# A change to a kernel

A Trainium2 kernel in Tile for eight cores. Each change is traced through the code before it is run; then its result is given, and at the end why.

## The inputs

From the reference program:

~~~python
kernel_name = 'mk_adj_resnorm_d2_adj_r2_b7542e'
~~~

The reference program's inputs, by name, type and shape, before any split over the cores:

~~~text
x: bfloat16 [8192, 128]
adj: bfloat16 [8192, 8192]
L0_gnn_weight: bfloat16 [128, 128]
L1_gnn_W_msg: bfloat16 [128, 128]
L1_gnn_b_msg: bfloat16 [128]
L1_gnn_W_ih: bfloat16 [384, 128]
L1_gnn_W_hh: bfloat16 [384, 128]
L1_gnn_b_ih: bfloat16 [384]
L1_gnn_b_hh: bfloat16 [384]
~~~

## The kernel

This version passes the check below.

~~~python
import concourse.bass as bass
import concourse.tile as tile
from concourse import mybir
from concourse.masks import make_identity
BF = mybir.dt.bfloat16
F32 = mybir.dt.float32
U32 = mybir.dt.uint32
ALU = mybir.AluOpType
ACTF = mybir.ActivationFunctionType
ENG = mybir.EngineType
N = 8192
NB = 8
P = 128
CA = 6
ORDER = [0, 4, 1, 5, 2, 6, 3, 7]
def input_shard_spec():
    return {
        "x": (("core_a", "core_b", "hbm"), None),
        "adj": (("core_a", "core_b", "hbm"), None),
    }
def kernel(tc, ins, outs):
    nc = tc.nc
    x, adj = ins["x"], ins["adj"]
    out = outs[0]
    groups = [list(range(8))]
    with (
        tc.tile_pool(name="big", bufs=1) as big,
        tc.tile_pool(name="cst", bufs=1) as cst,
        tc.tile_pool(name="sm", bufs=4) as sm,
    ):
        AT = big.tile([P, 32, 1024, 2], BF, name="AT")
        ATu = AT[:].rearrange("p a i e -> p a (i e)").bitcast(U32)
        DSP = [big.tile([P, 8, 2, P], BF, name=f"DSP{k}") for k in range(4)]
        X1 = [big.tile([P, 8, P], BF, name=f"X1_{b}") for b in range(NB)]
        def DS(b):
            k, e = divmod(b, 2)
            return DSP[k][:, :, e, :]
        with tc.collective(
            replica_groups=groups,
            shared_outs=[t[:] for t in DSP + X1],
            sems=21,
        ) as cc:
            stage_cm = tc.tile_pool(name="stage", bufs=5)
            stage = stage_cm.__enter__()
            stages = {}
            av = adj[:, :].rearrange(
                "(s k r e) (c z l) -> s k e z r c l", s=4, k=4, e=2, c=8, z=4
            )
            def load(b, s):
                k, e = divmod(b, 2)
                st = stage.tile([P, 2048], BF, name="st")
                for g in range(4):
                    nc.sync.dma_start(
                        out=st[32 * g : 32 * g + 32, :].rearrange("p (c l) -> p c l", c=8),
                        in_=av[s, k, e, g],
                    )
                stages[(b, s)] = st
            for s in range(4):
                load(0, s)
            xo = cst.tile([P, NB, P], BF, name="xo")
            for g in range(4):
                nc.scalar.dma_start(
                    out=xo[32 * g : 32 * g + 32, :, :].rearrange("p (k e) f -> p k (e f)", e=2),
                    in_=x[g * 256 : (g + 1) * 256, :].rearrange("(k q e) f -> q k (e f)", k=4, e=2),
                )
            w0 = cst.tile([P, P], BF, name="w0")
            nc.gpsimd.dma_start(out=w0[:], in_=ins["L0_gnn_weight"][:, :])
            ident = cst.tile([P, P], BF, name="ident")
            make_identity(nc, ident[:])
            ones = cst.tile([P, 1], BF, name="ones")
            nc.gpsimd.memset(ones[:], 1.0)
            mhalf = cst.tile([P, 1], F32, name="mhalf")
            nc.gpsimd.memset(mhalf[:], -0.5)
            epsl = cst.tile([P, 1], F32, name="epsl")
            nc.gpsimd.memset(epsl[:], 1e-5)
            epsd = cst.tile([P, 1], F32, name="epsd")
            nc.gpsimd.memset(epsd[:], 1e-6)
            zer = cst.tile([P, 512], BF, name="zer")
            nc.gpsimd.memset(zer[:], 0.0)
            sel = cst.tile([P, 4, P], F32, name="sel")
            nc.gpsimd.memset(sel[:], 0.0)
            wr = cst.tile([P, 7, P], BF, name="wr")
            nc.gpsimd.dma_start(out=wr[:, 0, :], in_=ins["L1_gnn_W_msg"][:, :])
            nc.gpsimd.dma_start(
                out=wr[:, 1:4, :], in_=ins["L1_gnn_W_ih"][:, :].rearrange("(t g) f -> g t f", t=3)
            )
            nc.gpsimd.dma_start(
                out=wr[:, 4:7, :], in_=ins["L1_gnn_W_hh"][:, :].rearrange("(t g) f -> g t f", t=3)
            )
            br = cst.tile([P, 7], BF, name="br")
            with nc.allow_non_contiguous_dma(reason="small bias vectors"):
                nc.gpsimd.dma_start(
                    out=br[:, 0:1], in_=ins["L1_gnn_b_msg"][:].rearrange("(g o) -> g o", o=1)
                )
                nc.gpsimd.dma_start(
                    out=br[:, 1:4], in_=ins["L1_gnn_b_ih"][:].rearrange("(t g) -> g t", t=3)
                )
                nc.gpsimd.dma_start(
                    out=br[:, 4:7], in_=ins["L1_gnn_b_hh"][:].rearrange("(t g) -> g t", t=3)
                )
            jj = cst.tile([P, 32], F32, name="jj")
            nc.vector.tensor_reduce(
                out=jj[:], in_=ident[:].rearrange("p (g r) -> p r g", g=4),
                axis=mybir.AxisListType.X, op=ALU.add,
            )
            for s in range(4):
                nc.vector.tensor_copy(out=sel[:, s, 32 * s : 32 * s + 32], in_=jj[:])
            wT = cst.tile([P, 7, P], BF, name="wT")
            S = cst.tile([P, NB, P], BF, name="S")
            dso = cst.tile([P, NB, P], BF, name="dso")
            dv = cst.tile([P, NB], F32, name="dv")
            x1o = cst.tile([P, NB, P], BF, name="x1o")
            pair = cst.tile([P, 2, NB, P], BF, name="pair")
            x1T, oo = pair[:, 0], pair[:, 1]
            junk = pair[:].rearrange("p t b f -> p (t b f)")[:, 0 : CA * 256]
            bias = cst.tile([P, 7], F32, name="bias")
            brz = cst.tile([P, 3], F32, name="brz")
            dummy = cst.tile([P, 1], F32, name="dummy")
            ov = out[:, :].rearrange("(c z k q e) f -> z k q c (e f)", c=8, z=4, k=4, e=2)
            with (
                tc.tile_pool(name="pp", bufs=1, space=bass.MemoryType.PSUM) as pp,
                tc.manual_schedule(engines={ENG.PE, ENG.DVE, ENG.Activation, ENG.Pool}),
            ):
                bk = [pp.tile([P, 512], F32, name=f"bk{i}") for i in range(8)]
                bb = [t[:].bitcast(BF).rearrange("p (b f) -> p b f", f=P) for t in bk]
                def acc(rb):
                    return bk[rb // 4][:, (rb % 4) * P : (rb % 4 + 1) * P]
                nc.scalar.activation(out=dummy[:], in_=epsl[:], func=ACTF.Sqrt)
                for h in range(2):
                    nc.tensor.matmul(
                        bk[h][:], lhsT=zer[:, 0:P], rhs=zer[:],
                        start=True, stop=False, skip_group_check=True,
                    )
                def support_in():
                    xT = stage.tile([P, NB, P], BF, name="xT", bufs=1)
                    for q in range(NB):
                        nc.tensor.transpose(bb[4][:, q, :], xo[:, q, :], ident[:])
                    nc.vector.tensor_copy(out=xT[:], in_=bb[4])
                    for q in range(NB):
                        nc.tensor.matmul(
                            bk[5 + q // 4][:, (q % 4) * P : (q % 4 + 1) * P],
                            lhsT=xT[:, q, :], rhs=w0[:],
                            start=(q % 4 == 0), stop=(q % 4 == 3), skip_group_check=True,
                        )
                def support_out():
                    for h, op in enumerate([nc.scalar.copy, nc.vector.tensor_copy]):
                        op(out=S[:, 4 * h : 4 * h + 4, :].rearrange("p b f -> p (b f)"), in_=bk[5 + h][:])
                def weights_in():
                    for w in range(7):
                        nc.tensor.transpose(bb[4][:, w, :], wr[:, w, :], ident[:])
                def weights_out():
                    nc.vector.tensor_copy(out=wT[:], in_=bb[4][:, 0:7, :])
                    nc.gpsimd.tensor_copy(out=bias[:], in_=br[:])
                    nc.gpsimd.tensor_tensor(
                        out=brz[:, 0:2], in0=bias[:, 1:3], in1=bias[:, 4:6], op=ALU.add
                    )
                    nc.gpsimd.tensor_scalar(
                        out=brz[:, 2:3], in0=brz[:, 1:2], scalar1=-1.0, scalar2=None, op0=ALU.mult
                    )
                def ATs(ck, e, b):
                    return AT[:, ck, b * P : (b + 1) * P, e]
                def mm(rb, jb):
                    k, e = divmod(jb, 2)
                    for R in range(8):
                        nc.tensor.matmul(
                            acc(rb), lhsT=ATs(R * 4 + k, e, rb), rhs=DS(jb)[:, R, :],
                            start=False, stop=(jb == NB - 1 and R == 7), skip_group_check=True,
                        )
                def loop(b):
                    nc.tensor.matmul(
                        acc(b), lhsT=ident[:], rhs=dso[:, b, :],
                        start=False, stop=False, skip_group_check=True,
                    )
                def scale(b):
                    last = b == NB - 1
                    dg = bk[2 + b % 2][:, b // 2 : b // 2 + 1]
                    dd = sm.tile([P, 1], F32, name="dd")
                    nc.scalar.activation(out=dd[:], in_=dg, func=ACTF.Identity, bias=epsd[:])
                    nc.gpsimd.tensor_tensor(out=dv[:, b : b + 1], in0=dd[:], in1=mhalf[:], op=ALU.pow)
                    eng = nc.vector if last else nc.gpsimd
                    eng.tensor_scalar(
                        out=dso[:, b, :], in0=S[:, b, :], scalar1=dv[:, b : b + 1], scalar2=None,
                        op0=ALU.mult,
                    )
                    cc.remote_dma_broadcast_einops(
                        DS(b), dso[:, b, :], remote_sem=cc.sems[b], repeat="R p f -> S p R f"
                    )
                    cc.wait_inc(cc.sems[b], 16, acquire=[DS(b)])
                for b in range(NB):
                    part = sm.tile([P, 4], F32, name="part")
                    for s in range(4):
                        if b:
                            load(b, s)
                        i0 = b * P + 32 * s
                        st = stages[(b, s)]
                        nc.vector.transpose(
                            out=ATu[:, :, i0 : i0 + 32],
                            in_=st[:].bitcast(U32).rearrange("p (a q) -> p a q", a=32),
                        )
                        nc.scalar.activation(
                            out=junk, in_=st[:, 0 : CA * 256], func=ACTF.Copy,
                            accum_out=part[:, s : s + 1],
                        )
                        if b == 0 and s == 1:
                            support_in()
                        if b == 0 and s == 2:
                            support_out()
                        if b == 1 and s == 1:
                            weights_out()
                        if b and s == 0:
                            scale(b - 1)
                    dg = bk[2 + b % 2][:, b // 2 : b // 2 + 1]
                    for s in range(4):
                        nc.tensor.matmul(
                            dg, lhsT=sel[:, s, :], rhs=part[:, s : s + 1],
                            start=(s == 0), stop=False, skip_group_check=True,
                        )
                    for t in range(8 * CA, 64):
                        nc.tensor.matmul(
                            dg, lhsT=ATs(t // 2, t % 2, b), rhs=ones[:],
                            start=False, stop=(t == 63), skip_group_check=True,
                        )
                    if b == 0:
                        weights_in()
                    else:
                        for jb in range(b - 1):
                            mm(b, jb)
                        for rb in range(b + 1):
                            mm(rb, b - 1)
                        loop(b - 1)
                scale(NB - 1)
                loop(NB - 1)
                def finish0(rb, mv, y, sd):
                    rs = sm.tile([P, 1], F32, name="rs")
                    nc.vector.reciprocal(out=rs[:], in_=sd[:])
                    nc.vector.tensor_scalar(
                        out=x1o[:, rb, :], in0=y[:], scalar1=mv[:, 0:1], scalar2=rs[:],
                        op0=ALU.subtract, op1=ALU.mult,
                    )
                    cc.remote_dma_broadcast_einops(
                        X1[rb][:], x1o[:, rb, :], remote_sem=cc.sems[8 + rb], repeat="R p f -> S p R f"
                    )
                    cc.wait_inc(cc.sems[8 + rb], 16, acquire=[X1[rb][:]])
                held = None
                for rb in ORDER:
                    mm(rb, NB - 1)
                    y = sm.tile([P, P], F32, name="y")
                    nc.vector.scalar_tensor_tensor(
                        out=y[:], in0=acc(rb), scalar=dv[:, rb : rb + 1],
                        in1=xo[:, rb, :], op0=ALU.mult, op1=ALU.add,
                    )
                    if held:
                        finish0(*held)
                    st6 = sm.tile([P, 6], F32, name="st6")
                    nc.vector.bn_stats(out=st6[:], in_=y[:])
                    mv = sm.tile([P, 2], F32, name="mv")
                    nc.vector.bn_aggr(out=mv[:], in_=st6[:])
                    sd = sm.tile([P, 1], F32, name="sd")
                    nc.scalar.activation(out=sd[:], in_=mv[:, 1:2], func=ACTF.Sqrt, bias=epsl[:])
                    held = (rb, mv, y, sd)
                finish0(*held)
                nc.scalar.activation(out=dummy[:], in_=epsl[:], func=ACTF.Sigmoid)
                stage_cm.__exit__(None, None, None)
                wk_cm = tc.tile_pool(name="wk", bufs=2)
                wk = wk_cm.__enter__()
                def flip(h):
                    for j in range(4):
                        nc.tensor.transpose(bb[6][:, 4 * h + j, :], x1o[:, 4 * h + j, :], ident[:])
                    nc.scalar.copy(out=x1T[:, 4 * h : 4 * h + 4, :], in_=bb[6][:, 4 * h : 4 * h + 4, :])
                pg = [bk[0], bk[1]]
                ph, pn, pm = bk[2], bk[3], bk[7]
                def hidden(b0, nb):
                    w = nb * P
                    xTc = x1T[:, b0 : b0 + nb, :].rearrange("p b f -> p (b f)")
                    for gi in range(2):
                        nc.tensor.matmul(
                            pg[gi][:, 0:w], lhsT=wT[:, 4 + gi, :], rhs=xTc,
                            start=True, stop=False, skip_group_check=True,
                        )
                    nc.tensor.matmul(ph[:, 0:w], lhsT=wT[:, 6, :], rhs=xTc, start=True, stop=True)
                def gru(b0, nb, ag, o, final):
                    w = nb * P
                    c = slice(o * P, o * P + w)
                    b0 = b0 + o
                    pys = [pm, bk[6]][o % 2]
                    xTc = x1T[:, b0 : b0 + nb, :].rearrange("p b f -> p (b f)")
                    agT = wk.tile([P, 512], BF, name="agT")
                    nc.vector.tensor_copy(out=agT[:, 0:w], in_=ag[:, c])
                    yield
                    nc.tensor.matmul(pys[:, 0:w], lhsT=wT[:, 0, :], rhs=agT[:, 0:w], start=True, stop=True)
                    ms = wk.tile([P, 512], BF, name="ms")
                    nc.scalar.activation(out=ms[:, 0:w], in_=pys[:, 0:w], func=ACTF.Relu, bias=bias[:, 0:1])
                    yield
                    for gi in range(2):
                        nc.tensor.matmul(
                            pg[gi][:, c], lhsT=wT[:, 1 + gi, :], rhs=ms[:, 0:w],
                            start=False, stop=True, skip_group_check=True,
                        )
                    nc.tensor.matmul(
                        pn[:, c], lhsT=wT[:, 3, :], rhs=ms[:, 0:w], start=True, stop=True,
                        skip_group_check=True,
                    )
                    gr = wk.tile([P, 512], BF, name="gr")
                    nc.scalar.activation(out=gr[:, 0:w], in_=pg[0][:, c], func=ACTF.Sigmoid, bias=brz[:, 0:1])
                    t1 = wk.tile([P, 512], F32, name="t1")
                    nc.vector.scalar_tensor_tensor(
                        out=t1[:, 0:w], in0=ph[:, c], scalar=bias[:, 6:7], in1=gr[:, 0:w],
                        op0=ALU.add, op1=ALU.mult,
                    )
                    nc.vector.tensor_tensor(out=t1[:, 0:w], in0=t1[:, 0:w], in1=pn[:, c], op=ALU.add)
                    yield
                    gz = wk.tile([P, 512], BF, name="gz")
                    nc.scalar.activation(out=gz[:, 0:w], in_=pg[1][:, c], func=ACTF.Sigmoid, bias=brz[:, 1:2])
                    nn = wk.tile([P, 512], BF, name="nn")
                    nc.scalar.activation(out=nn[:, 0:w], in_=t1[:, 0:w], func=ACTF.Tanh, bias=bias[:, 3:4])
                    xz = wk.tile([P, 512], BF, name="xz")
                    nc.vector.scalar_tensor_tensor(
                        out=xz[:, 0:w], in0=gz[:, 0:w], scalar=1.0, in1=xTc, op0=ALU.add, op1=ALU.mult,
                    )
                    oz = wk.tile([P, 512], BF, name="oz")
                    nc.vector.tensor_scalar(
                        out=oz[:, 0:w], in0=gz[:, 0:w], scalar1=-1.0, scalar2=1.0,
                        op0=ALU.mult, op1=ALU.add,
                    )
                    yield
                    u = wk.tile([P, 512], BF, name="u")
                    nc.vector.tensor_tensor(out=u[:, 0:w], in0=oz[:, 0:w], in1=nn[:, 0:w], op=ALU.mult)
                    if final and o:
                        nc.scalar.activation(out=dummy[:], in_=epsl[:], func=ACTF.Sqrt)
                    py = pys[:].rearrange("p (b f) -> p b f", f=P)
                    yield
                    for j in range(nb):
                        nc.tensor.matmul(
                            py[:, j, :], lhsT=xz[:, j * P : (j + 1) * P], rhs=ident[:],
                            start=(j == 0), stop=False, skip_group_check=True,
                        )
                    for j in range(nb):
                        nc.tensor.matmul(
                            py[:, j, :], lhsT=u[:, j * P : (j + 1) * P], rhs=ident[:],
                            start=False, stop=True, skip_group_check=True,
                        )
                    mv = sm.tile([P, 4, 2], F32, name="mv4")
                    sx = sm.tile([P, 4, 6], F32, name="sx")
                    for j in range(nb):
                        nc.vector.bn_stats(out=sx[:, j, :], in_=py[:, j, :])
                    for j in range(nb):
                        nc.vector.bn_aggr(out=mv[:, j, :], in_=sx[:, j, :])
                    ve = sm.tile([P, 4], F32, name="ve")
                    rs = sm.tile([P, 4], F32, name="rs4")
                    if final:
                        nc.scalar.activation(out=ve[:, 0:nb], in_=mv[:, 0:nb, 1], func=ACTF.Sqrt, bias=epsl[:])
                        yield
                        nc.vector.reciprocal(out=rs[:, 0:nb], in_=ve[:, 0:nb])
                    else:
                        nc.vector.tensor_scalar(
                            out=ve[:, 0:nb], in0=mv[:, 0:nb, 1], scalar1=1e-5, scalar2=None, op0=ALU.add
                        )
                        nc.gpsimd.tensor_tensor(
                            out=rs[:, 0:nb], in0=ve[:, 0:nb], in1=mhalf[:].to_broadcast([P, nb]), op=ALU.pow
                        )
                        yield
                    for j in range(nb):
                        nc.vector.tensor_scalar(
                            out=oo[:, b0 + j, :], in0=py[:, j, :], scalar1=mv[:, j, 0:1],
                            scalar2=rs[:, j : j + 1], op0=ALU.subtract, op1=ALU.mult,
                        )
                    if final:
                        cc.remote_dma_broadcast_einops(
                            DS(b0), oo[:, b0, :], remote_sem=cc.sems[12 + b0], repeat="R p f -> S p R f"
                        )
                        cc.wait_inc(cc.sems[12 + b0], 16, acquire=[DS(b0)])
                        if o:
                            store(b0 // 2, [nc.sync, nc.scalar])
                        return
                    for k in range(b0 // 2, (b0 + nb) // 2):
                        cc.remote_dma_broadcast_einops(
                            DSP[k][:].rearrange("p r e f -> p r (e f)"),
                            oo[:, 2 * k : 2 * k + 2, :].rearrange("p b f -> p (b f)"),
                            remote_sem=cc.sems[16 + k if k < 2 else 20], repeat="R p f -> S p R f",
                        )
                        cc.wait_inc(cc.sems[16 + k if k < 2 else 20], 16, acquire=[DSP[k][:]])
                        store(k, [nc.sync, nc.sync])
                def store(k, eng):
                    for g in range(4):
                        eng[g % 2].dma_start(
                            out=ov[g, k],
                            in_=DSP[k][32 * g : 32 * g + 32, :, :, :].rearrange("p r e f -> p r (e f)"),
                        )
                flip(0)
                run = None
                chunks = [(0, 4), (4, 2), (6, 2)]
                for ci, (b0, nb) in enumerate(chunks):
                    w = nb * P
                    ag = bk[4 + ci % 2]
                    for t, jb in enumerate(ORDER):
                        k, e = divmod(jb, 2)
                        for R in range(8):
                            nc.tensor.matmul(
                                ag[:, 0:w], lhsT=X1[jb][:, R, :],
                                rhs=AT[:, R * 4 + k, b0 * P : b0 * P + w, e],
                                start=(t == 0 and R == 0), stop=(t == NB - 1 and R == 7),
                                skip_group_check=True,
                            )
                        if ci == 0 and t == 3:
                            flip(1)
                        if run:
                            next(run, None)
                        if t == 6:
                            hidden(b0, nb)
                    if run:
                        for _ in run:
                            pass
                    run = gru(b0, nb, ag, 0, False) if ci < 2 else None
                runs = [gru(6, 1, ag, o, True) for o in range(2)]
                while runs:
                    runs = [r for r in runs if next(r, 0) is None]
                wk_cm.__exit__(None, None, None)
~~~

## The check

Each version is built for the chip and then run in the instruction-level simulator with its race detector on. The run must end, and the outputs must be finite and agree with the reference within bounds. A version can fail by a data race, a semaphore race, a deadlock, NaN or inf, wrong values, a read of memory that it has not written, or a refusal by the build. The simulator fills memory that was never written with NaN and refuses most reads of bytes that still belong to an earlier tile. Tile gives a tile its slot at its first write; tiles of one tag take their slots in the order in which the code first writes them, while other ready work may be reordered; a deadlock over slots is found when the kernel is built.

## Change 1, to the kernel above

~~~diff
--- before.py
+++ after.py
@@ -11,8 +11,8 @@
 N = 8192
 NB = 8
 P = 128
-CA = 6
-ORDER = [0, 4, 1, 5, 2, 6, 3, 7]
+CA = 5
+EARLY = [0, 0, 0, 3, 3, 3, 3, 0]
 def input_shard_spec():
     return {
         "x": (("core_a", "core_b", "hbm"), None),
@@ -75,9 +75,9 @@
             nc.gpsimd.memset(epsl[:], 1e-5)
             epsd = cst.tile([P, 1], F32, name="epsd")
             nc.gpsimd.memset(epsd[:], 1e-6)
-            zer = cst.tile([P, 512], BF, name="zer")
+            zer = cst.tile([P, 256], BF, name="zer")
             nc.gpsimd.memset(zer[:], 0.0)
-            sel = cst.tile([P, 4, P], F32, name="sel")
+            sel = cst.tile([P, 4, P], BF, name="sel")
             nc.gpsimd.memset(sel[:], 0.0)
             wr = cst.tile([P, 7, P], BF, name="wr")
             nc.gpsimd.dma_start(out=wr[:, 0, :], in_=ins["L1_gnn_W_msg"][:, :])
@@ -108,7 +108,9 @@
             wT = cst.tile([P, 7, P], BF, name="wT")
             S = cst.tile([P, NB, P], BF, name="S")
             dso = cst.tile([P, NB, P], BF, name="dso")
-            dv = cst.tile([P, NB], F32, name="dv")
+            own = cst.tile([P, NB, 2, P], BF, name="own")
+            sq = cst.tile([P, NB], F32, name="sq")
+            es = cst.tile([P, NB], F32, name="es")
             x1o = cst.tile([P, NB, P], BF, name="x1o")
             pair = cst.tile([P, 2, NB, P], BF, name="pair")
             x1T, oo = pair[:, 0], pair[:, 1]
@@ -124,11 +126,11 @@
                 bk = [pp.tile([P, 512], F32, name=f"bk{i}") for i in range(8)]
                 bb = [t[:].bitcast(BF).rearrange("p (b f) -> p b f", f=P) for t in bk]
                 def acc(rb):
-                    return bk[rb // 4][:, (rb % 4) * P : (rb % 4 + 1) * P]
+                    return bk[rb % 4][:, (rb // 4) * P : (rb // 4 + 1) * P]
                 nc.scalar.activation(out=dummy[:], in_=epsl[:], func=ACTF.Sqrt)
-                for h in range(2):
+                for h in range(4):
                     nc.tensor.matmul(
-                        bk[h][:], lhsT=zer[:, 0:P], rhs=zer[:],
+                        bk[h][:, 0:256], lhsT=zer[:, 0:P], rhs=zer[:],
                         start=True, stop=False, skip_group_check=True,
                     )
                 def support_in():
@@ -167,25 +169,36 @@
                             start=False, stop=(jb == NB - 1 and R == 7), skip_group_check=True,
                         )
                 def loop(b):
-                    nc.tensor.matmul(
-                        acc(b), lhsT=ident[:], rhs=dso[:, b, :],
-                        start=False, stop=False, skip_group_check=True,
-                    )
+                    for h in range(2):
+                        nc.tensor.matmul(
+                            acc(b), lhsT=ident[:], rhs=own[:, b, h, :],
+                            start=False, stop=False, skip_group_check=True,
+                        )
+                def root(b):
+                    dg = bk[7 - b % 2][:, b // 2 : b // 2 + 1]
+                    nc.scalar.activation(out=sq[:, b : b + 1], in_=dg, func=ACTF.Sqrt, bias=epsd[:])
                 def scale(b):
-                    last = b == NB - 1
-                    dg = bk[2 + b % 2][:, b // 2 : b // 2 + 1]
-                    dd = sm.tile([P, 1], F32, name="dd")
-                    nc.scalar.activation(out=dd[:], in_=dg, func=ACTF.Identity, bias=epsd[:])
-                    nc.gpsimd.tensor_tensor(out=dv[:, b : b + 1], in0=dd[:], in1=mhalf[:], op=ALU.pow)
-                    eng = nc.vector if last else nc.gpsimd
-                    eng.tensor_scalar(
-                        out=dso[:, b, :], in0=S[:, b, :], scalar1=dv[:, b : b + 1], scalar2=None,
-                        op0=ALU.mult,
+                    eng = nc.vector if b == NB - 1 else nc.gpsimd
+                    rq = sm.tile([P, 1], F32, name="rq")
+                    nc.vector.reciprocal(out=rq[:], in_=sq[:, b : b + 1])
+                    nc.vector.tensor_scalar(
+                        out=dso[:, b, :], in0=S[:, b, :], scalar1=rq[:], scalar2=None, op0=ALU.mult
                     )
                     cc.remote_dma_broadcast_einops(
                         DS(b), dso[:, b, :], remote_sem=cc.sems[b], repeat="R p f -> S p R f"
                     )
                     cc.wait_inc(cc.sems[b], 16, acquire=[DS(b)])
+                    tt = sm.tile([P, P], F32, name="tt", bufs=2)
+                    eng.tensor_scalar(
+                        out=tt[:], in0=xo[:, b, :], scalar1=sq[:, b : b + 1], scalar2=None, op0=ALU.mult
+                    )
+                    eng.tensor_tensor(out=tt[:], in0=tt[:], in1=dso[:, b, :], op=ALU.add)
+                    eng.tensor_copy(out=own[:, b, 0, :], in_=tt[:])
+                    eng.tensor_tensor(out=own[:, b, 1, :], in0=tt[:], in1=own[:, b, 0, :], op=ALU.subtract)
+                    eng.tensor_scalar(
+                        out=es[:, b : b + 1], in0=sq[:, b : b + 1], scalar1=sq[:, b : b + 1], scalar2=1e-5,
+                        op0=ALU.mult, op1=ALU.mult,
+                    )
                 for b in range(NB):
                     part = sm.tile([P, 4], F32, name="part")
                     for s in range(4):
@@ -201,40 +214,47 @@
                             out=junk, in_=st[:, 0 : CA * 256], func=ACTF.Copy,
                             accum_out=part[:, s : s + 1],
                         )
+                        if b and s == 0:
+                            scale(b - 1)
                         if b == 0 and s == 1:
                             support_in()
                         if b == 0 and s == 2:
                             support_out()
                         if b == 1 and s == 1:
                             weights_out()
-                        if b and s == 0:
-                            scale(b - 1)
-                    dg = bk[2 + b % 2][:, b // 2 : b // 2 + 1]
+                    ph2 = sm.tile([P, 2, 4], BF, name="ph2")
+                    nc.gpsimd.tensor_copy(out=ph2[:, 0, :], in_=part[:])
+                    nc.gpsimd.tensor_tensor(out=ph2[:, 1, :], in0=part[:], in1=ph2[:, 0, :], op=ALU.subtract)
+                    dg = bk[7 - b % 2][:, b // 2 : b // 2 + 1]
+                    for t in range(8 * CA, 64):
+                        nc.tensor.matmul(
+                            dg, lhsT=ATs(t // 2, t % 2, b), rhs=ones[:],
+                            start=(t == 8 * CA), stop=False, skip_group_check=True,
+                        )
                     for s in range(4):
-                        nc.tensor.matmul(
-                            dg, lhsT=sel[:, s, :], rhs=part[:, s : s + 1],
-                            start=(s == 0), stop=False, skip_group_check=True,
-                        )
-                    for t in range(8 * CA, 64):
-                        nc.tensor.matmul(
-                            dg, lhsT=ATs(t // 2, t % 2, b), rhs=ones[:],
-                            start=False, stop=(t == 63), skip_group_check=True,
-                        )
+                        for h in range(2):
+                            nc.tensor.matmul(
+                                dg, lhsT=sel[:, s, :], rhs=ph2[:, h, s : s + 1],
+                                start=False, stop=(s == 3 and h == 1), skip_group_check=True,
+                            )
+                    root(b)
                     if b == 0:
                         weights_in()
                     else:
-                        for jb in range(b - 1):
+                        for rb in range(EARLY[b - 1], b):
+                            mm(rb, b - 1)
+                        for jb in range(b):
                             mm(b, jb)
-                        for rb in range(b + 1):
-                            mm(rb, b - 1)
                         loop(b - 1)
+                    for rb in range(EARLY[b]):
+                        mm(rb, b)
                 scale(NB - 1)
                 loop(NB - 1)
-                def finish0(rb, mv, y, sd):
+                def finish0(rb, mv, sd):
                     rs = sm.tile([P, 1], F32, name="rs")
                     nc.vector.reciprocal(out=rs[:], in_=sd[:])
                     nc.vector.tensor_scalar(
-                        out=x1o[:, rb, :], in0=y[:], scalar1=mv[:, 0:1], scalar2=rs[:],
+                        out=x1o[:, rb, :], in0=acc(rb), scalar1=mv[:, 0:1], scalar2=rs[:],
                         op0=ALU.subtract, op1=ALU.mult,
                     )
                     cc.remote_dma_broadcast_einops(
@@ -242,22 +262,17 @@
                     )
                     cc.wait_inc(cc.sems[8 + rb], 16, acquire=[X1[rb][:]])
                 held = None
-                for rb in ORDER:
+                for rb in range(NB):
                     mm(rb, NB - 1)
-                    y = sm.tile([P, P], F32, name="y")
-                    nc.vector.scalar_tensor_tensor(
-                        out=y[:], in0=acc(rb), scalar=dv[:, rb : rb + 1],
-                        in1=xo[:, rb, :], op0=ALU.mult, op1=ALU.add,
-                    )
+                    st6 = sm.tile([P, 6], F32, name="st6")
+                    nc.vector.bn_stats(out=st6[:], in_=acc(rb))
                     if held:
                         finish0(*held)
-                    st6 = sm.tile([P, 6], F32, name="st6")
-                    nc.vector.bn_stats(out=st6[:], in_=y[:])
                     mv = sm.tile([P, 2], F32, name="mv")
                     nc.vector.bn_aggr(out=mv[:], in_=st6[:])
                     sd = sm.tile([P, 1], F32, name="sd")
-                    nc.scalar.activation(out=sd[:], in_=mv[:, 1:2], func=ACTF.Sqrt, bias=epsl[:])
-                    held = (rb, mv, y, sd)
+                    nc.scalar.activation(out=sd[:], in_=mv[:, 1:2], func=ACTF.Sqrt, bias=es[:, rb : rb + 1])
+                    held = (rb, mv, sd)
                 finish0(*held)
                 nc.scalar.activation(out=dummy[:], in_=epsl[:], func=ACTF.Sigmoid)
                 stage_cm.__exit__(None, None, None)
@@ -386,13 +401,12 @@
                             out=ov[g, k],
                             in_=DSP[k][32 * g : 32 * g + 32, :, :, :].rearrange("p r e f -> p r (e f)"),
                         )
-                flip(0)
                 run = None
                 chunks = [(0, 4), (4, 2), (6, 2)]
                 for ci, (b0, nb) in enumerate(chunks):
                     w = nb * P
                     ag = bk[4 + ci % 2]
-                    for t, jb in enumerate(ORDER):
+                    for t, jb in enumerate(range(NB)):
                         k, e = divmod(jb, 2)
                         for R in range(8):
                             nc.tensor.matmul(
@@ -401,8 +415,8 @@
                                 start=(t == 0 and R == 0), stop=(t == NB - 1 and R == 7),
                                 skip_group_check=True,
                             )
-                        if ci == 0 and t == 3:
-                            flip(1)
+                        if ci == 0 and t in (2, 4):
+                            flip(t // 2 - 1)
                         if run:
                             next(run, None)
                         if t == 6:
~~~

### Trace

1. The diff, in order.
   - `CA` goes 6 to 5; `EARLY` replaces `ORDER`.
   - `zer` becomes [128,256], and `sel` becomes BF.
   - `dv` goes; `own`, `sq` and `es` arrive in `cst`.
   - `acc(rb)` moves to `bk[rb % 4]`, columns 0:256; the zeroing loop covers four banks.
   - `loop` adds two `own` halves. `root` is new, and `dg` moves to `bk[7 - b % 2]`.
   - `scale` uses `sq`, tags `rq` and `tt` (bufs 2), and writes `own` and `es`. Its call moves above `support_in`.
   - `ph2` splits `part` into two BF parts; the diagonal sum starts with the `ones` matmuls.
   - The `mm` schedule is split by `EARLY`.
   - `finish0` reads `acc(rb)` directly; `y` goes.
   - Block order becomes `range(NB)`; `flip` runs at t = 2 and 4.

2. Does `CA = 5` still cover each row sum once? `st[:, 0 : CA * 256]` takes 1280 bf16, which is 640 u32 or 20 blocks of 32. The matmuls run t = 40..63, so `t // 2` is 20..31. Together these make 32 blocks. `junk` takes 1280 of the 2048 elements of `pair`. The count agrees.

3. Are the accumulators safe from a later `start=True`? The zero matmul writes `bk[h][:, 0:256]` for h = 0..3, which sets the bits on the columns of both `acc(h)` and `acc(h+4)`. The Trainium skill's PSUM page says that `first_mm` clears bits over the whole 2 KiB bank, so `dg` must not share these banks. `dg` is now in bank 7 for even b and 6 for odd b. Bank 6 also holds support blocks 4..7, but `support_out` reads them at b = 0, s = 2, before the first group at b = 1. At b = 2 the start in bank 7 clears the bits of column 0, but `root(0)` consumes that column and never accumulates on it again. The banks hold up.

4. Are the new operands legal? `root` reads PSUM on Activation. Pool touches only SBUF: `part`, `ph2`, `xo`, `dso`, `tt`, `own`, `sq`, `es`. `es` is sq·sq·1e-5 from a pointer scalar and an immediate. `sq[:, b]` is written by `root(b)` before `scale(b)`; `own[:, b]` is written in `scale(b)` before `loop(b)`; `es[:, rb]` is complete after `scale(7)`. Each new tile here has its writer first.

5. Is there space? Bytes per partition, using a 32-byte minimum:
   - `big`: AT 131072, DSP 16384, X1 16384, together 163840.
   - `cst`: xo 2048, w0 256, ident 256, zer 512, sel 1024, wr 1792, wT 1792, S 2048, dso 2048, own 4096, x1o 2048, pair 4096, jj 128, and ten small tiles 320, together 22464.
   - `stage`: 5·4096 + 2048 = 22528.
   - `sm`: ten small tags ·4·32 = 1280, `sx` 384, `tt` 1024, together 2688.

   The total is 211520, against about 208 KiB usable. It fits by about 1,300.

6. Does the new arithmetic keep the result? The accumulator gets neighbours + dso + sq·x, which is sq times the old `y`. Normalisation removes the scale, and `es` scales the epsilon by sq². The high and low halves in `own` carry the BF rounding residue, as does `ph2`. No wrong formula appears.

7. Who writes `DS(b)` before each `mm`? The only sender and waiter for block b is `scale(b)`, through `DS(b), dso[:, b, :], remote_sem=cc.sems[b]` and `cc.wait_inc(cc.sems[b], 16, acquire=[DS(b)])`. Inside the loop the call is `if b and s == 0: scale(b - 1)`, so `scale(b)` stands in trip b+1.
   - Trip b = 0: `EARLY[0]` is 0, so no early matmul is issued.
   - Trip b = 1: `scale(0)` runs, then `mm(0, 0)` and `mm(1, 0)`. Both follow the wait.
   - Trip b = 2: `scale(1)` runs, then `mm(0,1)`, `mm(1,1)`, `mm(2,0)`, `mm(2,1)`. All are covered.
   - Trip b = 3: `scale(2)` runs, then `mm(0..2, 2)` and `mm(3, 0..2)`, which are covered. The trip ends with `for rb in range(EARLY[b]): mm(rb, b)`, where `EARLY[3]` = 3, so it issues `mm(0,3)`, `mm(1,3)`, `mm(2,3)`.

8. Could something else have filled `DS(3)` by then? `DS(3)` is `DSP[1][:, :, 1, :]`. The writes so far are `DS(0)`, `DS(1)` and `DS(2)`; the last fills only `DSP[1][:, :, 0, :]`. No memset touches `DSP`. The output-phase writes into `DSP` come much later. `scale(3)` is reached only in trip 4 at s = 0, after these 24 matmuls in the code. `rhs=DS(jb)[:, R, :]` therefore reads bytes that this core has not acquired.

9. Can reordering rescue it? Dependencies follow the order of the code, so a read traced before a write stands before that write. `nc.tensor` is moreover in the `manual_schedule` set. No wait on `cc.sems[3]` precedes these matmuls. Locally, `dso[:, 3, :]` is not even computed yet in the order of the code.

10. What follows? Trips 4, 5 and 6 repeat it with `mm(0..2, 4)`, `mm(0..2, 5)` and `mm(0..2, 6)`. Trip 4 then issues only `range(EARLY[3], 4)`, that is `mm(3,3)`, plus `mm(4, 0..3)`, so blocks 0..2 never get a correct product for block 3. A faster core's broadcast into `DS(3)` is also unordered with this core's early read, which is a possible race. The never-filled bytes hold NaN.

11. The remaining places, briefly. `hidden` reuses banks 0..3 at t = 6 of chunk 0, after `finish0(7)` in code order. `flip(0)` at t = 2 and `flip(1)` at t = 4 both precede `hidden(0, 4)` and follow all writes of `x1o`. `bn_stats` of `acc(rb)` and `mm(rb+1)` use different banks, and same-bank pairs are serialised. Nothing fails here.

12. Ranking. The early read in trip 3 needs no unlucky schedule: its own core's send and wait lie behind it, and the first pass reaches `mm(0,3)` with `DS(3)` unwritten. The cross-core race comes at that read or after it. The forecast is a read of never-written memory at `mm(0, 3)`.

Verdict before the run: it reads memory that it has not written, or goes out of bounds (chance of passing: 4 in 100).

### Result

The version read memory that it had not written, or went out of bounds.

~~~text
concourse.bass_interp.WorkerFailure: Worker process crashed during simulation: 1 (exit code 1), 2 (exit code 1), 3 (exit code 1), 4 (exit code 1), 5 (exit code 1), 7 (exit code 1), 8 (exit code 1)
Worker 1 raised RuntimeError: Attempt to read data for sbuf tensor DSP1_105 (id: 8) accessed memory that's uninitialized
(The other workers' errors are in this exception's `raised`, and on stderr.)
~~~

## Trying a fix

Step 8 found this fault: the message's uninitialized `DSP1_105` is `DSP[1]`, whose half `DS(3)` is read by `mm(0, 3)` before `scale(3)`. The early products must follow that call; issuing them right after it keeps them ahead of the next block's diagonal sum and leaves `EARLY` as set.

~~~diff
--- before.py
+++ after.py
@@ -217,4 +217,6 @@
                         if b and s == 0:
                             scale(b - 1)
+                            for rb in range(EARLY[b - 1]):
+                                mm(rb, b - 1)
                         if b == 0 and s == 1:
                             support_in()
@@ -247,6 +249,4 @@
                             mm(b, jb)
                         loop(b - 1)
-                    for rb in range(EARLY[b]):
-                        mm(rb, b)
                 scale(NB - 1)
                 loop(NB - 1)
~~~

Each early `mm(rb, b - 1)` now follows the declared count on `DS(b - 1)`, and with `range(EARLY[b - 1], b)` every product is issued exactly once. The last block stays with the final loop. The PE now waits for the peers before the next diagonal sum, but that send rests only on the previous `root`, so no cycle forms. Space is unchanged. The new epsilon arithmetic and direct PSUM reads are still unrun and carry the remaining risk. Chance of passing: 87 in 100.

The patched version passed the check.

The run confirms the order and agrees with one product per pair of blocks; the patched version was not run on a chip. The patch cures the fault. In trips 4 to 7 it gives up running the diagonal sum ahead of the peers' arrival. "that send rests only on the previous `root`" is false: `dso` also reads `S`, and `scale` stands behind the s = 0 transpose on the Vector engine. No cycle follows.

## Why change 1 failed

The deciding rule is a settled fact of the collective calls: `wait_inc`, as called here, holds no engine, and later accesses of the acquired buffers wait. A matmul traced before it gets no wait. Before the change, `mm(rb, b - 1)` stood after `scale(b - 1)` in the code.

A chip would be harmed: TensorE would multiply stale or half-arrived bytes into `acc(0)` to `acc(2)`, and those products are never redone.

The trace in hindsight. The forecast was right. Steps 7 to 9 decided it, placing `mm(0,3)` ahead of `scale(3)`.

Step 11 has a false count: "`hidden` reuses banks 0..3". `hidden` writes `pg[0]`, `pg[1]` and `ph`, which are `bk[0]`, `bk[1]` and `bk[2]`; `bk[3]` is `pn`, first written in `gru`. The ordering drawn there is unaffected.

The printed message does not report the possible cross-core race of step 10. The patched version lacks it, because the same reads now follow the acquire. Its pass also leaves no failure in the space, bank and arithmetic checks of steps 2 to 6, as far as the simulator tests them.

To carry over. When matmuls or other reads are moved earlier in code that receives broadcast blocks, check for each block index that the call containing its send and `wait_inc(..., acquire=...)` comes before the first read in code order, including reads at the end of the previous trip.
